# A change to a kernel

A Trainium2 kernel in raw Bass. Each change is traced through the code before it is run; then its result is given, and at the end why.

## The reference

~~~python
import numpy as np
import jax
import jax.numpy as jnp
def _softmax(x, axis=-1):
    return jax.nn.softmax(x, axis=axis)
def _gelu(x):
    return jax.nn.gelu(x, approximate=True)
def _silu(x):
    return jax.nn.silu(x)
def _sigmoid(x):
    return jax.nn.sigmoid(x)
def _layernorm(x, axis=-1, eps=1e-05):
    m = jnp.mean(x, axis=axis, keepdims=True)
    v = jnp.var(x, axis=axis, keepdims=True)
    return (x - m) / jnp.sqrt(v + eps)
def _scatter_add(tgt, idx, src, axis=0):
    return tgt.at[idx].add(src)
def _segment_sum(src, seg, n):
    return jax.ops.segment_sum(src, seg, n)
kernel_name = 'mk_rec_standalone_d1_rec_r8_cd14e1'
def setup_inputs(seed: int=0):
    np.random.seed(seed)
    _w = jnp.asarray
    def _rec_inputs():
        import jax
        import jax.numpy as jnp
        _rk = jax.random.key(seed)
        r_F = -7.10856e-05 + 0.999911 * jax.random.normal(jax.random.fold_in(_rk, 1), (2048, 64, 128), jnp.float32)
        return r_F
    r_F = _rec_inputs()
    def _L0_rec_setup():
        import jax, jax.numpy as jnp
        import numpy as np
        B, NF, D = (1024, 64, 128)
        key = jax.random.key(seed)
        k1, k2, k3, k4 = jax.random.split(key, 4)
        F = jax.random.normal(k1, (B, NF, D), dtype=jnp.float32)
        W = jax.random.normal(k2, (NF, NF, D), dtype=jnp.float32) * 0.05
        K_w = jax.random.normal(k3, (D, D), dtype=jnp.float32) * (1.0 / np.sqrt(D))
        Q_w = jax.random.normal(k4, (D, D), dtype=jnp.float32) * (1.0 / np.sqrt(D))
        return {'F': F, 'W': W, 'K_w': K_w, 'Q_w': Q_w}
    _L0_rec_all = _L0_rec_setup()
    _L0_rec_in = {k: v for k, v in _L0_rec_all.items() if k in ('W', 'K_w', 'Q_w')}
    del _L0_rec_all
    return {'r_F': r_F, 'L0_rec_W': _L0_rec_in['W'], 'L0_rec_K_w': _L0_rec_in['K_w'], 'L0_rec_Q_w': _L0_rec_in['Q_w']}
def reference(r_F, L0_rec_W, L0_rec_K_w, L0_rec_Q_w):
    import jax
    import jax.numpy as jnp
    def _L0_rec_ref(F, W, K_w, Q_w):
        import jax, jax.numpy as jnp
        import numpy as np
        B, NF, D = (1024, 64, 128)
        Kf = jnp.einsum('bjd,ed->bje', F, K_w)
        S = jnp.einsum('bid,bjd->bij', F, Kf)
        out = jnp.einsum('bij,ijd->bid', S, W)
        out = out + jnp.einsum('bid,ed->bie', F, Q_w)
        return out
    y = _L0_rec_ref(r_F, L0_rec_W, L0_rec_K_w, L0_rec_Q_w)
    return y
_drawn_inputs = setup_inputs
def setup_inputs(seed=0):
    import zlib
    import numpy as np
    out = dict(_drawn_inputs(seed))
    spreads = {}
    factors = {}
    for name, (base, spread) in spreads.items():
        noise = np.random.default_rng([zlib.crc32(name.encode()), seed]).standard_normal(out[name].shape)
        drawn = base * np.exp(spread * noise) if base else spread * noise
        out[name] = jnp.asarray(drawn.astype(out[name].dtype))
    for name, factor in factors.items():
        out[name] = (out[name] * factor).astype(out[name].dtype)
    return out
~~~

## The kernel

This version passes the check below.

~~~python
from contextlib import ExitStack
import concourse.bass as bass
from concourse import mybir
F32 = mybir.dt.float32
F32R = mybir.dt.float32r
ALU = mybir.AluOpType
COPY = mybir.ActivationFunctionType.Copy
P = 128
D = 128
N = 64
B = 2048
TILES = B // P
UNITS = 8
UB = P // UNITS
TOK = UB * N
KP = UB // 2
HALF = N // 2
IR = HALF // UNITS
BANK = 512
CK = BANK // (2 * N)
CHUNKS = UNITS * TOK // BANK
FIRST = 4
FC = D + BANK
CUT = D + BANK // 2
PIECES = FIRST * TOK // BANK
PAIRS = UNITS // 2
RING = 6
SPLIT = 3
OBUF = 5
WARM = 7
LATE = 2
FILL = {1: 0, 2: 56}
FILL.update((t, 108) for t in range(3, TILES - 1))
FILL[TILES - 1] = 132
BOTH = [v for v in range(FIRST, TILES * UNITS) if v in (4, 5) or v >= UNITS and v % UNITS in (0, 4, 6)]
def build(nc, first, f_0, f_t, w, out):
    with ExitStack() as ctx:
        def sbuf(name, shape, dt=F32):
            return ctx.enter_context(nc.sbuf_tensor(name, shape, dt))
        def psum(name, shape):
            return ctx.enter_context(nc.psum_tensor(name, shape, F32))
        def sem(name):
            return ctx.enter_context(nc.semaphore(name))
        f_ring = sbuf("f_ring", [D, RING, 2, KP, 2, N])
        f_hi = sbuf("f_hi", [D, SPLIT, TOK], F32R)
        f_lo = sbuf("f_lo", [D, SPLIT, TOK], F32R)
        kf = sbuf("kf", [D, UNITS, KP, 2, N])
        s_t = sbuf("s_t", [P, HALF, P])
        w_sb = sbuf("w_sb", [P, HALF, D])
        q_out = sbuf("q_out", [D, 2, N, P])
        o_sb = sbuf("o_sb", [D, OBUF, IR, 2, P])
        raw = o_sb[:, 0:2, :, :, :].rearrange("d o x s b -> d (o x s b)")
        k_raw, q_raw = raw[:, 0:D], raw[:, FC:FC + D]
        f_raw = [raw[:, D:FC], raw[:, FC + D:2 * FC]]
        k_hi = sbuf("k_hi", [D, D], F32R)
        k_lo = sbuf("k_lo", [D, D], F32R)
        q_hi = sbuf("q_hi", [D, D], F32R)
        q_lo = sbuf("q_lo", [D, D], F32R)
        zeros = f_hi[:, 2, 0:P]
        ps = psum("ps", [P, 8, BANK])
        first_in = [sem(f"first_in{n}") for n in range(4)]
        f_first = [sem(f"f_first{n}") for n in range(PIECES)]
        f_in = [sem(f"f_in{n}") for n in range(RING)]
        w_in = sem("w_in")
        o_stored = [sem(f"o_stored{n}") for n in range(OBUF)]
        zeros_done = sem("zeros_done")
        khi_done, klo_done = sem("khi_done"), sem("klo_done")
        qhi_done, qlo_done = sem("qhi_done"), sem("qlo_done")
        fhi_first, fhi_dve, flo_first = sem("fhi_first"), sem("fhi_dve"), sem("flo_first")
        fhi_done, flo_done = sem("fhi_done"), sem("flo_done")
        k_done, kf_copied = sem("k_done"), sem("kf_copied")
        q_done, q_copied = sem("q_done"), sem("q_copied")
        s_done, s_copied, s_copied_act = sem("s_done"), sem("s_copied"), sem("s_copied_act")
        o_done, out_done = sem("o_done"), sem("out_done")
        o_half, out_half = sem("o_half"), sem("out_half")
        def row_bank(t, k):
            return [0, 6, 4, 0, 2, 6, 4, 0][k] if t == TILES - 1 else 2 * k % 8
        def stored(slot, n):
            last = (TILES - 1) * UNITS
            return sum(16 if b >= last else 32 for b in range(slot, n, OBUF))
        def q_bank(c):
            late = c - (TILES * CHUNKS - LATE)
            return ps[:, 4 + late if late >= 0 else (2 * c + 1) % 8, :]
        def wait(eng, semaphore, count):
            if count > 0:
                eng.wait_ge(semaphore, count)
        def f_cols(c):
            return f_ring[:, c // 4, c // 2 % 2, c % 2 * CK:(c % 2 + 1) * CK, :, :].rearrange("d k h i -> d (k h i)")
        def half_cols(h):
            return slice(h * (BANK // 2), (h + 1) * (BANK // 2))
        def piece_cols(c):
            return slice(c % 2 * BANK, (c % 2 + 1) * BANK)
        def f_unit(v):
            return f_ring[:, v // 2 % RING, v % 2, :, :, :].rearrange("d k h i -> d (k h i)")
        def f_loads(v):
            return v // 2 // RING + (1 if v // 2 % RING >= 2 else 0)
        def scores_of(p):
            return ps[:, 2 * p:2 * p + 2, :].rearrange("p e (k s m) -> p s m (e k)", k=KP, s=2)
        def same_cols(p):
            return slice(2 * p * KP, 2 * (p + 1) * KP)
        def cross_cols(p):
            return slice(N + 2 * p * KP, N + 2 * (p + 1) * KP)
        def scores_of_unit(e):
            return ps[:, e, :].rearrange("p (k s m) -> p s m k", k=KP, s=2)
        def same_unit(e):
            return slice(e * KP, (e + 1) * KP)
        def cross_unit(e):
            return slice(N + e * KP, N + (e + 1) * KP)
        lower, upper = slice(0, N), slice(N, P)
        block = ctx.enter_context(nc.Block())
        @block.sync
        def _(sp):
            def load_first(c):
                sp.dma_start(f_cols(c), f_0[c, :, :]).then_inc(f_first[c], 16)
            def load_f(p):
                sp.dma_start(f_ring[:, p % RING, :, :, :, :].rearrange("d u k h i -> d (u k h i)"),
                             f_t[p, :, :]).then_inc(f_in[p % RING], 16)
            def store(t, k):
                n = t * UNITS + k
                sp.wait_ge(out_done, n + 1)
                src = o_sb[:, n % OBUF, :, :, :].rearrange("d x s b -> d (x s b)")
                if t == TILES - 1:
                    sp.dma_start(out[t, k, :, :], src).then_inc(o_stored[n % OBUF], 16)
                    return
                for part in (slice(0, D // 2), slice(D // 2, D)):
                    sp.dma_start(out[t, k, part, :], src[part, :]).then_inc(o_stored[n % OBUF], 16)
            sp.dma_start(raw[:, 0:CUT], first[:, 0:CUT]).then_inc(first_in[0], 16)
            sp.dma_start(raw[:, FC + CUT:2 * FC], first[:, FC + CUT:2 * FC]).then_inc(first_in[3], 16)
            for c in range(2, PIECES):
                load_first(c)
            load_first(0)
            load_first(1)
            for p in range(2, RING):
                load_f(p)
            sp.dma_start(w_sb[:, :, :].rearrange("j m d -> j (m d)"), w).then_inc(w_in, 16)
            for t in range(TILES):
                if t >= 1:
                    for k in range(4, UNITS):
                        store(t - 1, k)
                if t < TILES - 1:
                    for k in range(4):
                        store(t, k)
            t = TILES - 1
            slot = t * UNITS % OBUF
            half = o_sb[:, slot, :, :, :].rearrange("d (h x) s b -> d h (x s b)", h=2)
            sp.wait_ge(out_half, 1)
            sp.dma_start(out[t, 0, :, 0:IR * P], half[:, 0, :]).then_inc(o_stored[slot], 16)
            sp.wait_ge(out_done, t * UNITS + 1)
            sp.dma_start(out[t, 0, :, IR * P:2 * IR * P], half[:, 1, :]).then_inc(o_stored[slot], 16)
            for k in range(1, UNITS):
                store(t, k)
            for n in range(OBUF):
                sp.wait_ge(o_stored[n], stored(n, TILES * UNITS) + (16 if n == slot else 0))
        @block.scalar
        def _(act):
            def split_first(c):
                act.wait_ge(f_first[c], 16)
                wait(act, q_done, 2 * (c // 2 - SPLIT) + 2)
                nc.scalar.activation(f_hi[:, c // 2 % SPLIT, piece_cols(c)], f_cols(c), COPY).then_inc(fhi_first, 1)
            def split_f(v):
                if v >= TILES * UNITS:
                    return
                act.wait_ge(f_in[v // 2 % RING], 16 * f_loads(v))
                act.wait_ge(q_done, 2 * (v - SPLIT) + 2)
                nc.scalar.activation(f_hi[:, v % SPLIT, :], f_unit(v), COPY).then_inc(fhi_done, 1)
            def copy_kf(t, c):
                act.wait_ge(k_done, t * CHUNKS + c + 1)
                nc.scalar.activation(kf[:, c // 2, c % 2 * CK:(c % 2 + 1) * CK, :, :].rearrange("d k h i -> d (k h i)"),
                                     ps[:, 2 * c % 8, :], COPY).then_inc(kf_copied, 1)
            def copy_q(t, c):
                act.wait_ge(q_done, t * CHUNKS + c + 1)
                if c == 0:
                    wait(act, out_done, (t - 1) * UNITS)
                at = c * CK
                nc.scalar.activation(
                    q_out[:, t % 2, :, :].rearrange("d i (h b) -> d i h b", h=2)[:, :, :, at:at + CK],
                    q_bank(t * CHUNKS + c).rearrange("d (k h i) -> d i h k", k=CK, h=2),
                    COPY).then_inc(q_copied, 1)
            def copy_s(t, p):
                act.wait_ge(s_done, t * UNITS + 2 * p + 2)
                src, same, cross = scores_of(p), same_cols(p), cross_cols(p)
                nc.scalar.activation(s_t[:, :, same], src[:, 0, :, :], COPY)
                nc.scalar.activation(s_t[upper, :, cross], src[lower, 1, :, :], COPY)
                nc.scalar.activation(s_t[lower, :, cross], src[upper, 1, :, :], COPY).then_inc(s_copied_act, 1)
            def load_next(t, j):
                p = t * PAIRS + j + RING
                if p < TILES * PAIRS:
                    act.wait_ge(s_done, t * UNITS + 2 * j + 2)
                    act.dma_start(f_ring[:, p % RING, :, :, :, :].rearrange("d u k h i -> d (u k h i)"),
                                  f_t[p, :, :]).then_inc(f_in[p % RING], 16)
            act.dma_start(raw[:, CUT:FC], first[:, CUT:FC]).then_inc(first_in[1], 16)
            act.dma_start(raw[:, FC:FC + CUT], first[:, FC:FC + CUT]).then_inc(first_in[2], 16)
            act.wait_ge(first_in[0], 16)
            nc.scalar.activation(k_hi[:, :], k_raw, COPY).then_inc(khi_done, 1)
            act.wait_ge(first_in[1], 16)
            nc.scalar.activation(f_hi[:, 0, half_cols(1)], f_raw[0][:, half_cols(1)], COPY).then_inc(fhi_first, 1)
            act.wait_ge(first_in[2], 16)
            nc.scalar.activation(q_hi[:, :], q_raw, COPY).then_inc(qhi_done, 1)
            act.wait_ge(first_in[3], 16)
            nc.scalar.activation(f_hi[:, 0, piece_cols(1)], f_raw[1], COPY).then_inc(fhi_first, 1)
            copy_kf(0, 0)
            copy_q(0, 0)
            split_first(3)
            copy_kf(0, 1)
            copy_q(0, 1)
            copy_kf(0, 2)
            split_first(5)
            copy_q(0, 2)
            copy_kf(0, 3)
            copy_q(0, 3)
            split_first(7)
            for c in range(4, CHUNKS):
                copy_kf(0, c)
                copy_q(0, c)
                if c == 7:
                    split_f(6)
                if c == 9:
                    split_f(7)
                if c == 13:
                    split_f(9)
            split_f(10)
            for t in range(1, TILES):
                copy_s(t - 1, 1)
                copy_s(t - 1, 3)
                load_next(t - 1, 0)
                for c in range(CHUNKS):
                    copy_kf(t, c)
                    if t < TILES - 1 or c < CHUNKS - LATE:
                        copy_q(t, c)
                    if c in (3, 7, 11):
                        load_next(t - 1, c // 4 + 1)
                    if c % 4 == 1:
                        split_f(t * UNITS + 3 + c // 2)
                split_f((t + 1) * UNITS + 2)
            t, e = TILES - 1, UNITS - 1
            copy_s(t, 1)
            copy_s(t, 2)
            act.wait_ge(s_done, t * UNITS + e + 1)
            src, same, cross = scores_of_unit(e), same_unit(e), cross_unit(e)
            nc.scalar.activation(s_t[:, :, same], src[:, 0, :, :], COPY)
            nc.scalar.activation(s_t[upper, :, cross], src[lower, 1, :, :], COPY)
            nc.scalar.activation(s_t[lower, :, cross], src[upper, 1, :, :], COPY).then_inc(s_copied_act, 1)
            for c in range(CHUNKS - LATE, CHUNKS):
                copy_q(t, c)
        @block.vector
        def _(dve):
            def low_half(h):
                nc.vector.tensor_tensor(f_lo[:, 0, half_cols(h)], f_raw[0][:, half_cols(h)], f_hi[:, 0, half_cols(h)].bitcast(F32),
                                        ALU.subtract).then_inc(flo_first, 1)
            def low_piece(c):
                slot, cols = c // 2 % SPLIT, piece_cols(c)
                nc.vector.tensor_tensor(f_lo[:, slot, cols], f_raw[1] if c == 1 else f_cols(c), f_hi[:, slot, cols].bitcast(F32),
                                        ALU.subtract).then_inc(flo_first, 1)
            def low_first(c):
                dve.wait_ge(fhi_first, (c + 3) // 2)
                low_piece(c)
            def both_first(c):
                dve.wait_ge(f_first[c], 16)
                wait(dve, q_done, 2 * (c // 2 - SPLIT) + 2)
                if c == 4:
                    dve.wait_ge(k_done, 1)
                nc.vector.tensor_copy(f_hi[:, c // 2 % SPLIT, piece_cols(c)], f_cols(c)).then_inc(fhi_dve, 1)
                dve.wait_ge(fhi_dve, c // 2 + 1)
                low_piece(c)
            def low_unit(v):
                nc.vector.tensor_tensor(f_lo[:, v % SPLIT, :], f_unit(v), f_hi[:, v % SPLIT, :].bitcast(F32),
                                        ALU.subtract).then_inc(flo_done, 1)
            def low_f(v):
                if v >= TILES * UNITS:
                    return
                dve.wait_ge(fhi_done, sum(1 for x in range(FIRST, v + 1) if x not in BOTH))
                low_unit(v)
            def both_f(v):
                if v >= TILES * UNITS:
                    return
                dve.wait_ge(f_in[v // 2 % RING], 16 * f_loads(v))
                dve.wait_ge(q_done, 2 * (v - SPLIT) + 2)
                nc.vector.tensor_copy(f_hi[:, v % SPLIT, :], f_unit(v)).then_inc(fhi_dve, 1)
                dve.wait_ge(fhi_dve, 4 + sum(1 for x in BOTH if x <= v))
                low_unit(v)
            def copy_s(t, p):
                dve.wait_ge(s_done, t * UNITS + 2 * p + 2)
                src, same, cross = scores_of(p), same_cols(p), cross_cols(p)
                nc.vector.tensor_copy(s_t[:, :, same], src[:, 0, :, :])
                nc.vector.tensor_copy(s_t[upper, :, cross], src[lower, 1, :, :])
                nc.vector.tensor_copy(s_t[lower, :, cross], src[upper, 1, :, :]).then_inc(s_copied, 1)
            def sum_out(t, k):
                n = t * UNITS + k
                dve.wait_ge(o_done, n + 1)
                if k == 0:
                    dve.wait_ge(q_copied, (t + 1) * CHUNKS)
                again = 16 if n - OBUF == (TILES - 1) * UNITS else 0
                wait(dve, o_stored[n % OBUF], stored(n % OBUF, n) + again)
                bank = row_bank(t, k)
                nc.vector.tensor_tensor(
                    o_sb[:, n % OBUF, :, :, :].rearrange("d x s b -> d s x b"),
                    ps[:, bank:bank + 2, :].rearrange("d s (x b) -> d s x b", x=IR),
                    q_out[:, t % 2, :, :].rearrange("d (s m) b -> d s m b", s=2)[:, :, k * IR:(k + 1) * IR, :],
                    ALU.add).then_inc(out_done, 1)
            def half_sum(half):
                t = TILES - 1
                m = half * (IR // 2)
                return nc.vector.tensor_tensor(
                    o_sb[:, t * UNITS % OBUF, m:m + IR // 2, :, :].rearrange("d x s b -> d s x b"),
                    ps[:, 2 * half:2 * half + 2, 0:BANK // 2].rearrange("d s (x b) -> d s x b", x=IR // 2),
                    q_out[:, t % 2, :, :].rearrange("d (s m) b -> d s m b", s=2)[:, :, m:m + IR // 2, :],
                    ALU.add)
            nc.vector.memset(zeros.bitcast(F32), 0.0).then_inc(zeros_done, 1)
            dve.wait_ge(first_in[0], 16)
            nc.vector.tensor_copy(f_hi[:, 0, half_cols(0)], f_raw[0][:, half_cols(0)]).then_inc(fhi_dve, 1)
            dve.wait_ge(fhi_dve, 1)
            low_half(0)
            dve.wait_ge(khi_done, 1)
            nc.vector.tensor_tensor(k_lo[:, :], k_raw, k_hi[:, :].bitcast(F32),
                                    ALU.subtract).then_inc(klo_done, 1)
            dve.wait_ge(fhi_first, 1)
            low_half(1)
            dve.wait_ge(qhi_done, 1)
            nc.vector.tensor_tensor(q_lo[:, :], q_raw, q_hi[:, :].bitcast(F32),
                                    ALU.subtract).then_inc(qlo_done, 1)
            low_first(1)
            for c in range(2, PIECES, 2):
                both_first(c)
                low_first(c + 1)
            both_f(4)
            both_f(5)
            low_f(6)
            low_f(7)
            both_f(8)
            low_f(9)
            for t in range(TILES - 1):
                v = (t + 1) * UNITS
                copy_s(t, 0)
                low_f(v + 2)
                copy_s(t, 2)
                low_f(v + 3)
                both_f(v + 4)
                low_f(v + 5)
                both_f(v + 6)
                low_f(v + 7)
                both_f(v + 8)
                low_f(v + 9)
                for k in range(UNITS):
                    sum_out(t, k)
            t = TILES - 1
            copy_s(t, 0)
            e = UNITS - 2
            dve.wait_ge(s_done, t * UNITS + e + 1)
            src, same, cross = scores_of_unit(e), same_unit(e), cross_unit(e)
            nc.vector.tensor_copy(s_t[:, :, same], src[:, 0, :, :])
            nc.vector.tensor_copy(s_t[upper, :, cross], src[lower, 1, :, :])
            nc.vector.tensor_copy(s_t[lower, :, cross], src[upper, 1, :, :]).then_inc(s_copied, 1)
            n = t * UNITS
            dve.wait_ge(o_half, 1)
            dve.wait_ge(q_copied, TILES * CHUNKS)
            dve.wait_ge(o_stored[n % OBUF], stored(n % OBUF, n))
            half_sum(0).then_inc(out_half, 1)
            dve.wait_ge(o_done, n + 1)
            half_sum(1).then_inc(out_done, 1)
            for k in range(1, UNITS):
                sum_out(t, k)
        @block.tensor
        def _(pe):
            def three(dst, w_hi, w_lo, hi, lo):
                nc.tensor.matmul(dst, w_hi[:, :], hi, start=True, stop=False)
                nc.tensor.matmul(dst, w_hi[:, :], lo, start=False, stop=False)
                return nc.tensor.matmul(dst, w_lo[:, :], hi, start=False, stop=True)
            def k_product(c):
                three(ps[:, 2 * c % 8, :], k_hi, k_lo, f_hi[:, c // 2 % SPLIT, piece_cols(c)],
                      f_lo[:, c // 2 % SPLIT, piece_cols(c)]).then_inc(k_done, 1)
            def q_product(c):
                three(q_bank(c), q_hi, q_lo, f_hi[:, c // 2 % SPLIT, piece_cols(c)],
                      f_lo[:, c // 2 % SPLIT, piece_cols(c)]).then_inc(q_done, 1)
            def k_halves():
                pe.wait_ge(khi_done, 1)
                for h in range(2):
                    dst, cols = ps[:, 0, half_cols(h)], half_cols(h)
                    pe.wait_ge(fhi_first if h else fhi_dve, 1)
                    nc.tensor.matmul(dst, k_hi[:, :], f_hi[:, 0, cols], start=True, stop=False)
                    pe.wait_ge(flo_first, h + 1)
                    nc.tensor.matmul(dst, k_hi[:, :], f_lo[:, 0, cols], start=False, stop=False)
                    pe.wait_ge(klo_done, 1)
                    ins = nc.tensor.matmul(dst, k_lo[:, :], f_hi[:, 0, cols], start=False, stop=True)
                ins.then_inc(k_done, 1)
            def project(t):
                for c in range(CHUNKS):
                    n = t * CHUNKS + c
                    if n == 0:
                        k_halves()
                        pe.wait_ge(qlo_done, 1)
                        q_product(n)
                        continue
                    if n < PIECES:
                        pe.wait_ge(flo_first, n + 2)
                    elif n % 2 == 0:
                        pe.wait_ge(flo_done, n // 2 - FIRST + 1)
                    if c >= 4:
                        pe.wait_ge(kf_copied, n - 3)
                    elif t >= 1:
                        pe.wait_ge(s_copied_act if c % 2 else s_copied, (t - 1) * 2 + c // 2 + 1)
                    k_product(n)
                    if c >= 4:
                        pe.wait_ge(q_copied, n - 3)
                    if t < TILES - 1 or c < CHUNKS - LATE:
                        q_product(n)
                    if t >= 1:
                        for x in range(FILL[t] * c // CHUNKS, FILL[t] * (c + 1) // CHUNKS):
                            pe.wait_ge(zeros_done, 1)
            def scores(t, e):
                v = t * UNITS + e
                for k in range(KP):
                    for h in range(2):
                        rows = f_ring[:, v // 2 % RING, v % 2, k, h, :].rearrange("d (s m) -> d s m", s=2)
                        if h:
                            rows = rows[:, ::-1, :]
                        ins = nc.tensor.matmul(ps[h * N:(h + 1) * N, e, k * N:(k + 1) * N],
                                               kf[:, e, k, h, :], rows, start=True, stop=True)
                ins.then_inc(s_done, 1)
            def scores_tile(t):
                for e in range(UNITS):
                    if t == 0:
                        pe.wait_ge(kf_copied, max(2 * e + 2, 13 + e // 2))
                        if e % 2:
                            pe.wait_ge(q_copied, 13 + e // 2)
                        if e == 0:
                            for c in range(2):
                                pe.wait_ge(f_first[c], 16)
                    elif e % 2 == 0:
                        pe.wait_ge(out_done, (t - 1) * UNITS + 5 + e // 2)
                    scores(t, e)
            def row_block(t, k):
                bank = row_bank(t, k)
                split = t == TILES - 1 and k == 0
                for x in range(IR):
                    m = k * IR + x
                    at, col = (bank + 2 * (x // 2), x % 2 * P) if split else (bank, x * P)
                    for s in range(2):
                        half = slice(s * N, (s + 1) * N)
                        cols = s_t[half, m, :].rearrange("p (h b) -> p h b", h=2)
                        if s:
                            cols = cols[:, ::-1, :]
                        ins = nc.tensor.matmul(ps[:, at + s, col:col + P], w_sb[half, m, :], cols,
                                               start=True, stop=True)
                    if split and x == IR // 2 - 1:
                        ins.then_inc(o_half, 1)
                ins.then_inc(o_done, 1)
            def rows_tile(t):
                if t == 0:
                    pe.wait_ge(w_in, 16)
                if t == TILES - 1:
                    pe.wait_ge(s_copied_act, 2 * t + 2)
                    for c in range(CHUNKS - LATE, CHUNKS):
                        q_product(t * CHUNKS + c)
                    pe.wait_ge(s_copied, 2 * t + 2)
                    pe.wait_ge(s_copied_act, 2 * t + 3)
                for k in range(UNITS):
                    if t == TILES - 1 and k >= 3:
                        pe.wait_ge(out_half if k == 3 else out_done, 1 if k == 3 else t * UNITS + k - 3)
                    elif k >= 4:
                        pe.wait_ge(out_done, t * UNITS + k - 3)
                    elif t < TILES - 1:
                        pe.wait_ge(kf_copied, (t + 1) * CHUNKS + 13 + k)
                        pe.wait_ge(q_copied, min((t + 1) * CHUNKS + 13 + k, TILES * CHUNKS - LATE))
                    elif k == 2:
                        pe.wait_ge(q_copied, TILES * CHUNKS)
                    row_block(t, k)
            pe.wait_ge(zeros_done, 1)
            for n in range(WARM):
                nc.tensor.matmul(ps[:, 0, :], zeros, zeros.unsqueeze(1).broadcast_to([D, BANK // P, P]), start=True, stop=True)
            project(0)
            for t in range(TILES):
                scores_tile(t)
                if t < TILES - 1:
                    project(t + 1)
                rows_tile(t)
def kernel(r_F, L0_rec_W, L0_rec_K_w, L0_rec_Q_w):
    import numpy as np
    import concourse.bacc as bacc
    from concourse.bass_utils import run_bass_kernel_spmd
    f = np.asarray(r_F).reshape(B // (2 * UB), 2 * TOK, D)
    k_t, q_t = np.asarray(L0_rec_K_w).T, np.asarray(L0_rec_Q_w).T
    arrays = {
        "first": np.concatenate([k_t, f[0, 0:BANK].T, q_t, f[0, BANK:2 * BANK].T], 1),
        "f_0": np.ascontiguousarray(f[:2].reshape(PIECES, BANK, D).transpose(0, 2, 1)),
        "f_t": np.ascontiguousarray(f.transpose(0, 2, 1)),
        "w": np.ascontiguousarray(np.asarray(L0_rec_W).reshape(2, HALF, N, D).transpose(0, 2, 1, 3)).reshape(P, HALF * D),
    }
    nc = bacc.Bacc("TRN2", target_bir_lowering=False, num_devices=1, dynamic_dma_scratch_size=1024)
    args = [nc.dram_tensor(n, a.shape, F32, kind="ExternalInput").ap() for n, a in arrays.items()]
    out = nc.dram_tensor("out", (TILES, UNITS, D, 2 * IR * P), F32, kind="ExternalOutput").ap()
    build(nc, *args, out)
    r = run_bass_kernel_spmd(nc, [arrays], core_ids=[0])
    o = np.asarray(r.results[0]["out"]).reshape(TILES, UNITS, D, IR, 2, 2, N)
    return np.ascontiguousarray(o.transpose(0, 6, 5, 4, 1, 3, 2)).reshape(B, N, D)
~~~

## The check

Each version is built for the chip and then run in the instruction-level simulator with its race detector on. The run must end, and the outputs must be finite and agree with the reference within bounds. A version can fail by a data race, a semaphore race, a deadlock, NaN or inf, wrong values, a read of memory that it has not written, or a refusal by the build. The simulator fills memory that was never written with NaN and refuses most reads of bytes that still belong to an earlier tile.

## Change 1, to the kernel above

~~~diff
--- before.py
+++ after.py
@@ -29,6 +29,7 @@
 OBUF = 5
 WARM = 7
 LATE = 2
+HALVES = 1
 FILL = {1: 0, 2: 56}
 FILL.update((t, 108) for t in range(3, TILES - 1))
 FILL[TILES - 1] = 132
@@ -73,11 +74,9 @@
         s_done, s_copied, s_copied_act = sem("s_done"), sem("s_copied"), sem("s_copied_act")
         o_done, out_done = sem("o_done"), sem("out_done")
         o_half, out_half = sem("o_half"), sem("out_half")
+        q_copied_dve = sem("q_copied_dve")
         def row_bank(t, k):
             return [0, 6, 4, 0, 2, 6, 4, 0][k] if t == TILES - 1 else 2 * k % 8
-        def stored(slot, n):
-            last = (TILES - 1) * UNITS
-            return sum(16 if b >= last else 32 for b in range(slot, n, OBUF))
         def q_bank(c):
             late = c - (TILES * CHUNKS - LATE)
             return ps[:, 4 + late if late >= 0 else (2 * c + 1) % 8, :]
@@ -118,12 +117,8 @@
             def store(t, k):
                 n = t * UNITS + k
                 sp.wait_ge(out_done, n + 1)
-                src = o_sb[:, n % OBUF, :, :, :].rearrange("d x s b -> d (x s b)")
-                if t == TILES - 1:
-                    sp.dma_start(out[t, k, :, :], src).then_inc(o_stored[n % OBUF], 16)
-                    return
-                for part in (slice(0, D // 2), slice(D // 2, D)):
-                    sp.dma_start(out[t, k, part, :], src[part, :]).then_inc(o_stored[n % OBUF], 16)
+                sp.dma_start(out[t, k, :, :],
+                             o_sb[:, n % OBUF, :, :, :].rearrange("d x s b -> d (x s b)")).then_inc(o_stored[n % OBUF], 16)
             sp.dma_start(raw[:, 0:CUT], first[:, 0:CUT]).then_inc(first_in[0], 16)
             sp.dma_start(raw[:, FC + CUT:2 * FC], first[:, FC + CUT:2 * FC]).then_inc(first_in[3], 16)
             for c in range(2, PIECES):
@@ -141,16 +136,19 @@
                     for k in range(4):
                         store(t, k)
             t = TILES - 1
-            slot = t * UNITS % OBUF
-            half = o_sb[:, slot, :, :, :].rearrange("d (h x) s b -> d h (x s b)", h=2)
-            sp.wait_ge(out_half, 1)
-            sp.dma_start(out[t, 0, :, 0:IR * P], half[:, 0, :]).then_inc(o_stored[slot], 16)
-            sp.wait_ge(out_done, t * UNITS + 1)
-            sp.dma_start(out[t, 0, :, IR * P:2 * IR * P], half[:, 1, :]).then_inc(o_stored[slot], 16)
-            for k in range(1, UNITS):
+            for k in range(HALVES):
+                slot = (t * UNITS + k) % OBUF
+                half = o_sb[:, slot, :, :, :].rearrange("d (h x) s b -> d h (x s b)", h=2)
+                sp.wait_ge(out_half, k + 1)
+                sp.dma_start(out[t, k, :, 0:IR * P], half[:, 0, :]).then_inc(o_stored[slot], 16)
+                sp.wait_ge(out_done, t * UNITS + k + 1)
+                sp.dma_start(out[t, k, :, IR * P:2 * IR * P], half[:, 1, :]).then_inc(o_stored[slot], 16)
+            for k in range(HALVES, UNITS):
                 store(t, k)
             for n in range(OBUF):
-                sp.wait_ge(o_stored[n], stored(n, TILES * UNITS) + (16 if n == slot else 0))
+                in_halves = [k for k in range(HALVES) if (t * UNITS + k) % OBUF == n]
+                uses = len(range(n, TILES * UNITS, OBUF)) + len(in_halves)
+                sp.wait_ge(o_stored[n], 16 * uses)
         @block.scalar
         def _(act):
             def split_first(c):
@@ -240,8 +238,15 @@
             nc.scalar.activation(s_t[:, :, same], src[:, 0, :, :], COPY)
             nc.scalar.activation(s_t[upper, :, cross], src[lower, 1, :, :], COPY)
             nc.scalar.activation(s_t[lower, :, cross], src[upper, 1, :, :], COPY).then_inc(s_copied_act, 1)
-            for c in range(CHUNKS - LATE, CHUNKS):
-                copy_q(t, c)
+            copy_q(t, CHUNKS - 2)
+            act.wait_ge(q_done, TILES * CHUNKS)
+            at = P // 2 - CK
+            for s in range(2):
+                rows = slice(s * HALF + IR, (s + 1) * HALF)
+                ins = nc.scalar.activation(
+                    q_out[:, t % 2, :, :].rearrange("d i (h b) -> d i h b", h=2)[:, rows, :, at:at + CK],
+                    q_bank(TILES * CHUNKS - 1).rearrange("d (k h i) -> d i h k", k=CK, h=2)[:, rows, :, :], COPY)
+            ins.then_inc(q_copied, 1)
         @block.vector
         def _(dve):
             def low_half(h):
@@ -289,21 +294,22 @@
                 dve.wait_ge(o_done, n + 1)
                 if k == 0:
                     dve.wait_ge(q_copied, (t + 1) * CHUNKS)
-                again = 16 if n - OBUF == (TILES - 1) * UNITS else 0
-                wait(dve, o_stored[n % OBUF], stored(n % OBUF, n) + again)
+                again = 1 if 0 <= n - OBUF - (TILES - 1) * UNITS < HALVES else 0
+                wait(dve, o_stored[n % OBUF], (n // OBUF + again) * 16)
                 bank = row_bank(t, k)
                 nc.vector.tensor_tensor(
                     o_sb[:, n % OBUF, :, :, :].rearrange("d x s b -> d s x b"),
                     ps[:, bank:bank + 2, :].rearrange("d s (x b) -> d s x b", x=IR),
                     q_out[:, t % 2, :, :].rearrange("d (s m) b -> d s m b", s=2)[:, :, k * IR:(k + 1) * IR, :],
                     ALU.add).then_inc(out_done, 1)
-            def half_sum(half):
+            def half_sum(k, half):
                 t = TILES - 1
                 m = half * (IR // 2)
+                bank, col = (2 * half, 0) if k == 0 else (row_bank(t, k), half * (BANK // 2))
                 return nc.vector.tensor_tensor(
-                    o_sb[:, t * UNITS % OBUF, m:m + IR // 2, :, :].rearrange("d x s b -> d s x b"),
-                    ps[:, 2 * half:2 * half + 2, 0:BANK // 2].rearrange("d s (x b) -> d s x b", x=IR // 2),
-                    q_out[:, t % 2, :, :].rearrange("d (s m) b -> d s m b", s=2)[:, :, m:m + IR // 2, :],
+                    o_sb[:, (t * UNITS + k) % OBUF, m:m + IR // 2, :, :].rearrange("d x s b -> d s x b"),
+                    ps[:, bank:bank + 2, col:col + BANK // 2].rearrange("d s (x b) -> d s x b", x=IR // 2),
+                    q_out[:, t % 2, :, :].rearrange("d (s m) b -> d s m b", s=2)[:, :, k * IR + m:k * IR + m + IR // 2, :],
                     ALU.add)
             nc.vector.memset(zeros.bitcast(F32), 0.0).then_inc(zeros_done, 1)
             dve.wait_ge(first_in[0], 16)
@@ -350,14 +356,33 @@
             nc.vector.tensor_copy(s_t[:, :, same], src[:, 0, :, :])
             nc.vector.tensor_copy(s_t[upper, :, cross], src[lower, 1, :, :])
             nc.vector.tensor_copy(s_t[lower, :, cross], src[upper, 1, :, :]).then_inc(s_copied, 1)
-            n = t * UNITS
-            dve.wait_ge(o_half, 1)
-            dve.wait_ge(q_copied, TILES * CHUNKS)
-            dve.wait_ge(o_stored[n % OBUF], stored(n % OBUF, n))
-            half_sum(0).then_inc(out_half, 1)
-            dve.wait_ge(o_done, n + 1)
-            half_sum(1).then_inc(out_done, 1)
-            for k in range(1, UNITS):
+            dve.wait_ge(q_done, TILES * CHUNKS)
+            at = P // 2 - CK
+            for s in range(2):
+                rows = slice(s * HALF, s * HALF + IR)
+                ins = nc.vector.tensor_copy(
+                    q_out[:, t % 2, :, :].rearrange("d i (h b) -> d i h b", h=2)[:, rows, :, at:at + CK],
+                    q_bank(TILES * CHUNKS - 1).rearrange("d (k h i) -> d i h k", k=CK, h=2)[:, rows, :, :])
+            ins.then_inc(q_copied_dve, 1)
+            for k in range(HALVES):
+                n = t * UNITS + k
+                if k == 0:
+                    dve.wait_ge(o_half, 1)
+                    dve.wait_ge(q_copied, TILES * CHUNKS - 1)
+                    dve.wait_ge(q_copied_dve, 1)
+                else:
+                    dve.wait_ge(o_done, n + 1)
+                if k == 1:
+                    dve.wait_ge(q_copied, TILES * CHUNKS)
+                again = 1 if 0 <= k - OBUF < HALVES else 0
+                dve.wait_ge(o_stored[n % OBUF], (n // OBUF + again) * 16)
+                half_sum(k, 0).then_inc(out_half, 1)
+                if k == 0:
+                    dve.wait_ge(o_done, n + 1)
+                half_sum(k, 1).then_inc(out_done, 1)
+            if HALVES == 1:
+                dve.wait_ge(q_copied, TILES * CHUNKS)
+            for k in range(HALVES, UNITS):
                 sum_out(t, k)
         @block.tensor
         def _(pe):
@@ -463,6 +488,7 @@
                         pe.wait_ge(q_copied, min((t + 1) * CHUNKS + 13 + k, TILES * CHUNKS - LATE))
                     elif k == 2:
                         pe.wait_ge(q_copied, TILES * CHUNKS)
+                        pe.wait_ge(q_copied_dve, 1)
                     row_block(t, k)
             pe.wait_ge(zeros_done, 1)
             for n in range(WARM):
~~~

### Trace

1. The hunks in order.
   - `HALVES = 1` is added, along with semaphore `q_copied_dve`. The helper `stored` is removed.
   - `store` now issues one DMA per block (16) where it issued two half-partition DMAs (32).
   - The sync tail loops over `HALVES`, and its final waits are recomputed.
   - ScalarE's last chunk copy (c = 15 of tile 15) keeps rows 4..31 and 36..63 of `q_out`, reading PSUM bank 5.
   - `sum_out` gets a new `o_stored` count. `half_sum` takes `k`.
   - VectorE copies rows 0..3 and 32..35 of the last chunk, then runs the halves loop with new waits.
   - TensorE at k = 2 of the last tile also waits on `q_copied_dve`.

2. Constants: UB = 16, TOK = 1024, CK = 4, CHUNKS = 16, IR = 4, TILES = 16, UNITS = 8, OBUF = 5. The last tile starts at n = 120, in slot 0. TILES * CHUNKS = 256.

3. Do the store counts still agree?
   - Each block n < 120 now adds 16 to `o_stored[n % 5]`. The wait is `(n // OBUF + again) * 16`.
   - n = 0..4 wait for nothing. n = 5 waits for 16, which is the store of n = 0.
   - n = 63, slot 3: the earlier users are 3, 8, .., 58, twelve of them, and 63 // 5 = 12.
   - n = 120: 24 * 16 covers 0, 5, .., 115.
   - n = 125: `n - OBUF - 120` = 0 < 1, so again = 1 and the count is 26 * 16. That is 24 single stores plus the two halves of 120.
   - n = 126: the difference is 1, so again = 0 and the count is 25 * 16, users 1..121. This is right.

4. Can a count be met by different increments? Block n + 5 of a slot is stored only after its sum, and that sum waited for the full count of n. Only the two halves of 120 share a semaphore in flight, and the readers wait for both (n = 125 and the end). No intermediate value is used while they are in flight.

5. Final waits: slot 0 has 26 uses (0..125) plus one, so 27 * 16. The increments are 24 + 2 + 1 = 27. Slot 1 has 26 uses, 1..126, all single. Slot 3 has 25, 3..123. All match, so no hang. `stored` has no remaining caller: `sum_out`, the half sum and the tail all changed.

6. Is the single DMA well formed? `out[t, k, :, :]` is [128, 1024], and the source is [128, 8 * 128]. The last tile already had this form. Each store still waits for `out_done >= n + 1`.

7. Does the split copy cover chunk 15?
   - `at = P // 2 - CK` = 60, equal to c * CK = 15 * 4.
   - VectorE rows for s = 0, 1 are 0..3 and 32..35. ScalarE rows are 4..31 and 36..63. The union is 0..63, with no overlap in `q_out` bytes.
   - `q_bank(255)`: late = 1, so bank 5, [d, i, h, k]. After slicing, both sides are [128, 4, 2, 4] on VectorE and [128, 28, 2, 4] on ScalarE.
   - Both destinations are fp32 SBUF, and both engines may read PSUM.

8. Who last used these `q_out` bytes? Slot t % 2 = 1 was read by tile 13's sums on VectorE, many instructions earlier. ScalarE's c = 0 copy waits `out_done` for (t - 1) * 8 blocks, which includes tile 13. The other chunks write other columns. VectorE's new write follows its own old reads by all of tile 14's work and several waits, so no stale bytes are met.

9. Is bank 5 written before the reads? TensorE waits `s_copied_act` 2t + 2, then issues q products 254 and 255 to banks 4 and 5. Both readers wait `q_done` 256, incremented by the last matmul. TensorE's next write to banks 4 and 5 is `row_block` k = 2 (`row_bank` = 4), now waiting for `q_copied` 256 and `q_copied_dve` 1. Row k = 0 uses banks 0..3, and k = 1 uses 6 and 7. Each write is ordered against both readers.

10. What do the sums read?
    - k = 0 uses q rows s * 32 + 0..3 with all 128 columns. Chunks 0..14 are covered by `q_copied` 255 and chunk 15 by `q_copied_dve` 1, and the VectorE producer's wait is explicit. ScalarE increments `q_copied` in order, so 255 means chunk 14 was copied.
    - For k >= 1 the rows are ScalarE's, and `dve.wait_ge(q_copied, TILES * CHUNKS)` stands before the loop.
    - Only the second VectorE copy increments. The queue is strict FIFO and the first copy precedes it, and the same-engine reader comes after a semaphore wait on the later one.

11. Half sum for k = 0: bank = 2 * half, col = 0, so banks 0/1 and then 2/3, as `row_block`'s split writes them. The first needs `o_half` 1 and the second `o_done` 121. TensorE k = 3 rewrites banks 0/1 after `out_half` 1. k = 4 rewrites 2/3 after `out_done` 121. k = 5 rewrites 6/7 after 122. These are intact.

12. Could the new waits form a cycle? VectorE signals `s_copied` before waiting `q_done` 256. TensorE issues the late q products after ScalarE's p = 2 copy alone, then waits `s_copied` 32 and `s_copied_act` 33. ScalarE signals 33 before waiting on q chunk 14. TensorE's k = 2 wait follows k = 0 and k = 1, needing nothing from the sums. No cycle exists.

13. Do two engines meet in one bank? ScalarE and VectorE both read bank 5, all four quadrants, after `q_done` 256, and nothing orders the two reads. The Trainium skill's PSUM page says that even ScalarE-read with VectorE-read on one bank and quadrant collides on silicon. Where the passing code divided the score copies between the two engines, it gave them separate banks: unit 6 and unit 7 were split by bank.

14. How likely is an actual meeting, and what would it be here? VectorE's reads are 32 elements each and can start as soon as `q_done` reaches 256. ScalarE may first finish unit 7's copies, and then chunk 14 from bank 4. An overlap is possible but narrow. Neither access writes, so no order of the two alters any byte. A race defined by changing data does not exist, but a bank rule covering reads would catch it. The printed lines do not settle which rule the detector applies.

15. Weighing: counts, coverage, ordering of writes, operand shapes and progress all close. The riskiest new access is the VectorE read of bank 5 beside ScalarE's. Against writes it is closed by `pe.wait_ge(q_copied_dve, 1)` and by `dve.wait_ge(q_done, TILES * CHUNKS)`. Only the read-against-read bank rule remains, and it would show as B. The forecast is a pass, with that as the main doubt.

Verdict before the run: it passes the check (chance of passing: 62 in 100).

### Result

The version failed with a data race.

~~~text
PsumBankConflict: PSUM bank conflict (core 0): Activation READ(ps) and the earlier DVE READ(ps) both use PSUM bank 5, partitions 0-31, and nothing orders them: the earlier instruction is DVE instruction #405 and engine Activation is only synchronized with DVE instructions through #397.
Prior Instruction I-2791 : DVE TensorCopy out=[dt.float32@q_out_set+12348:[[16384, 128], [64, 8], [1, 4]]] in=[dt.float32@ps_set+2592:[[4096, 128], [1, 4], [64, 2], [128, 4]]]  update:S[q_copied_dve]++1
Current Instruction I-1865 : ACT Activation wait:S[q_done]>=256 out=[dt.float32@q_out_set+8764:[[16384, 128], [64, 56], [1, 4]]] in=[dt.float32@ps_set+2564:[[4096, 128], [1, 28], [64, 2], [128, 4]], 0, 1, 0] func=ActivationFunctionType.Copy 
~~~

## Trying a fix

Step 13 found this: DVE #405's TensorCopy and ACT's I-1865 both read bank 5, partitions 0-31, but Activation is synchronized only through DVE #397. ACT's `q_done` 256 does not order it after DVE; it must also wait for `q_copied_dve` 1, which preserves the row split.

~~~diff
--- before.py
+++ after.py
@@ -241,4 +241,5 @@
             copy_q(t, CHUNKS - 2)
             act.wait_ge(q_done, TILES * CHUNKS)
+            act.wait_ge(q_copied_dve, 1)
             at = P // 2 - CK
             for s in range(2):
~~~

The second VectorE copy raises `q_copied_dve`, so both of its bank 5 reads precede both ScalarE reads. VectorE needs only `q_done` 256 at that point, and ScalarE has already given the signals that TensorE needs, so no cycle arises. The count of 1 is never consumed. Chunk 14 stays in bank 4, and the store counts add up. The remaining risk is a later conflict that this message hid. Chance of passing: 92 in 100.

The patched version passed the check.

The run confirms that the added wait clears the conflict and that nothing it hid fails the check; the patched version was not run on a chip. The patch cures the fault. It gives up the overlap of the two engines' copies from bank 5 and keeps the row split. The cause's "must also wait for `q_copied_dve` 1" is too strong: VectorE could wait for ScalarE instead. In the patch as run, the `q_done` wait kept above the new one is implied by it.

## Why change 1 failed

The deciding rule is that accesses to one PSUM bank and quadrant by two engines need an order between them, reads against reads included. The message applies it, and the PSUM page of the Trainium skill agrees: overlapping ScalarE and VectorE reads raised `PSUM_COLLISION` on 20 of 20 executes and mostly returned wrong data. A chip is exposed whenever the copies overlap. Before the change, ScalarE alone copied this chunk.

The trace in hindsight. Step 13 reached the exact pair. Step 14 then discounted it with "A race defined by changing data does not exist" and "possible but narrow", and step 15 forecast a pass.

The assumption was that read against read might lie outside the check. The result reports this conflict between two reads as a data race, and the PSUM page that step 13 cites includes two reads. A narrow window is no defence either, since the message objects that nothing orders the accesses, whatever their timing.

Step 9 asked only whether TensorE's writes before and after were ordered against the two readers, which they are. The store counts of steps 3 to 5 recount correctly, and the patched version passed with them untouched.

To carry over. When one PSUM bank's evacuation is divided between ScalarE and VectorE, look for an order between the two readers of each quadrant, made by a wait of one on the other, directly or through another engine. A shared wait on the TensorE producer does not order them against each other, and disjoint columns or a read-only access do not help.
